# A change to a kernel

A Trainium2 kernel in raw Bass. Each change is traced through the code before it is run; then its result is given, and at the end why.

## The inputs

From the reference program:

~~~python
kernel_name = 'mk_perceiver_d1_seqx_r4_8b0b00'
~~~

The reference program's inputs, by name, type and shape:

~~~text
x: float32 [128, 32, 256]
ctx_1024: float32 [128, 257, 256]
mask_BxSxS2_ff0: float32 [128, 32, 257]
L0_xattn_Wq: float32 [256, 256]
L0_xattn_bq: float32 [256]
L0_xattn_Wk: float32 [256, 256]
L0_xattn_bk: float32 [256]
L0_xattn_Wv: float32 [256, 256]
L0_xattn_bv: float32 [256]
L0_xattn_Wo: float32 [256, 256]
L0_xattn_bo: float32 [256]
L0_attn_W_in: float32 [784, 256]
L0_attn_conv_w: float32 [768, 4]
L0_attn_conv_b: float32 [768]
L0_attn_A_param: float32 [16]
L0_attn_dt_bias: float32 [16]
L0_attn_W_out: float32 [256, 256]
L0_ffn_w_router: float32 [8, 256]
L0_ffn_w_gate: float32 [8, 256, 704]
L0_ffn_w_up: float32 [8, 256, 704]
L0_ffn_w_down: float32 [8, 704, 256]
~~~

## The kernel

This version passes the check below. Parts that the changes do not touch are left out, as marked.

~~~python
import concourse.bass as bass
from concourse import mybir
from contextlib import ExitStack
F32 = mybir.dt.float32
F32R = mybir.dt.float32r
I32 = mybir.dt.int32
U32 = mybir.dt.uint32
ALU = mybir.AluOpType
ACT = mybir.ActivationFunctionType
AX = mybir.AxisListType
P = 128
B, Q, S, D = 128, 32, 257, 256
H, HD = 16, 16
E, F, TOPK = 8, 704, 2
NH = D // P
# ... lines 16 to 18 left out
TOK = B * Q
HG = P // Q
NG = H // HG
# ... lines 22 to 25 left out
NC = 3 * D // P
EPS = 1e-5
FC = (F + P - 1) // P
# ... lines 29 to 36 stand in the diff
TCOL = (E + 1) * TPE
ATANH = [2 * k + 1 for k in range(7, 0, -1)]
PARAMS = dict(wq=NH * D, wk=NH * D, wv=NH * D, wo=NH * D, wdt=NH * H, wout=NH * D,
              wrt=NH * E, bq=NH, bk=NH, bv=NH, bo=D, convw=NC * KC, convb=NC, apar=H, dtb=H)
CONSTS = dict(ident=P, sel=Q, hm=HG, dm=HG, er=D, ep=D, trib=P, tris=P, ones=P, gt=Q, le=Q,
              bm8=P // HD, iota8=E, tok=2 * TOPK, nhalf=1, eps=1)
def columns(widths):
    at, out = 0, {}
# ... lines 45 to 49 left out
CCOL, NCON = columns(CONSTS)
def held(eng, met, *waits):
    for _, value in waits:
        if not isinstance(value, int):
            eng.compute_val(value)
    eng.wait_ge(*met)
    for sem, value in waits:
        at_least(eng, sem, value)
def at_least(eng, sem, value):
    if not isinstance(value, int) or value > 0:
        eng.wait_ge(sem, value)
def perceiver(nc, xd, ctxd, ctxl, maskd, pard, wxbcd, cond, padd, wgd, wud, wdd, outd):
    zbuf = nc.dram_tensor("zbuf", (TOK, D), F32).ap()
    table = nc.dram_tensor("slot_table", (P * TCOL, 4), I32).ap()
    d_high = nc.dram_tensor("d_high", (P, E * FC * D), F32).ap()
    d_low = nc.dram_tensor("d_low", (P, E * FC * D), F32).ap()
    keep = ExitStack()
    with keep:
        con = keep.enter_context(nc.sbuf_tensor("con", [P, NCON], F32))
        wg = keep.enter_context(nc.sbuf_tensor("wg", [P, E, NH, F], F32))
        wu = keep.enter_context(nc.sbuf_tensor("wu", [P, E, NH, F], F32))
        wd = keep.enter_context(nc.sbuf_tensor("wd", [P, E, FC, D], F32R))
# ... lines 72 to 78 stand in the diff
        wd_in = keep.enter_context(nc.semaphore("wd_in"))
        def cst(name):
            a, b = CCOL[name]
            return con[:, a:b]
        attend(nc, xd, ctxd, ctxl, maskd, pard, wxbcd, cond, padd, wgd, wud, wdd, d_high, d_low, zbuf, table, outd, con, cst, wg, wu, wd,
               par, tab, info, tab_in, info_done, w_in, wd_in)
        spare = [par[:, TCOL * 4:], con[:, CCOL["er"][0]:CCOL["tris"][1]]]
# ... lines 86 to 88 left out
def attend(nc, xd, ctxd, ctxl, maskd, pard, wxbcd, cond, padd, wgd, wud, wdd, d_high, d_low, zbuf, table, outd, con, cst, wg, wu, wd,
           par, tab, info, tab_in, info_done, w_in, wd_in):
    own = ExitStack()
    with own:
        def sb(name, shape, dt=F32):
            return own.enter_context(nc.sbuf_tensor(name, shape, dt))
        def ps(name):
            return own.enter_context(nc.psum_tensor(name, [P, 512], F32))
        def sem(name):
# ... lines 98 to 106 stand in the diff
        def halves(name):
            return prm(name).rearrange("p (a n) -> p a n", a=NH)
        wq, wk, wv, wo = (halves(n) for n in ("wq", "wk", "wv", "wo"))
        wdt, wout, wrt = (halves(n) for n in ("wdt", "wout", "wrt"))
        ident, ones = cst("ident"), cst("ones")
        room = wd[:, :, :, :].rearrange("p e c d -> p (e c d)").bitcast(F32)
        used = [0]
        def part(n):
            used[0] += n
            assert used[0] <= E * FC * D
            return room[:, used[0] - n:used[0]]
# ... lines 118 to 139 left out
        raw, raw_hi, raw_lo = part(PIECE), part(PIECE), part(PIECE)
        xt, z1 = part(D), part(D)
# ... lines 142 to 158 left out
        spare = wg[:, :, :, :].rearrange("p e c n -> p (e c n)")
        cut = [0]
# ... lines 161 to 175 left out
        SC = [ps(f"sc{r}") for r in range(NG)]
        PT = ps("pt")
        M = ps("m")
# ... lines 179 to 209 left out
        ynT_ready, ynT_done, y_ready, x2_done = sem("ynT_ready"), sem("ynT_done"), sem("y_ready"), sem("x2_done")
# ... lines 211 to 215 left out
        ranked, rank_done, gate_sum, whole, col_done, row_a, row_b = (
            sem("ranked"), sem("rank_done"), sem("gate_sum"), sem("whole"), sem("col_done"), sem("row_a"), sem("row_b"))
        pay_done, chosen_done = sem("pay_done"), sem("chosen_done")
# ... lines 219 to 225 stand in the diff
            for i in range(4):
                tile(i)
            with eng.Fori(4, NT - 3) as i:
# ... lines 229 to 242 left out
        def _(sp):
            def load_ctx(i, b):
                if not (isinstance(i, int) and i == 0):
                    sp.wait_ge(lo_done, 4 * i + b - 3)
                sp.dma_start(ctx[:, b:b + 1], ctxd[:, bass.ds(4 * i + b, 1), :, :]).then_inc(ctx_in[b], 16)
# ... lines 248 to 254 left out
            def load_x(i):
                if not (isinstance(i, int) and i == 0):
                    sp.wait_ge(z1_done, i)
                sp.dma_start(xt[:, :], xd[bass.ds(P * i, P), :]).then_inc(xt_in, 16)
            def load_residual(j):
                if not (isinstance(j, int) and j == 0):
                    sp.wait_ge(x1_done, j)
                sp.dma_start(xr[:, :], xd[bass.ds(P * j, P), :]).then_inc(xr_in, 16)
            def store_z3(j):
                sp.wait_ge(z3_done, j + 1)
                sp.dma_start(outd[bass.ds(P * j, P), :], x2[:, :]).then_inc(x2_out, 16)
                sp.dma_start(zbuf[bass.ds(P * j, P), :], z3[:, :]).then_inc(z3_out, 16)
# ... lines 267 to 335 left out
        def _(pe):
            def mm(out, lhsT, rhs, start=True, stop=True):
                return nc.tensor.matmul(out, lhsT, rhs, start=start, stop=stop)
# ... lines 339 to 348 left out
            def project_k(i, b):
                n = 4 * i + b
                pe.wait_ge(lo_done, n + 1)
                hi, lo = ctx_hi[:, b % 2], ctx_lo[:, b % 2]
# ... lines 353 to 361 left out
            def project_v(i, b):
                n = 4 * i + b
                hi, lo = ctx_hi[:, b % 2], ctx_lo[:, b % 2]
# ... lines 365 to 593 left out
            turn_z1(1)
            steps(pe, tile)
# ... lines 596 to 603 stand in the diff
            def copy(out, in_, **kw):
                return nc.scalar.activation(out, in_, ACT.Copy, **kw)
# ... lines 606 to 639 left out
            def take2(dst, ready, done, j):
                act.wait_ge(ready, j + 1)
                copy(dst[:, :, :], M2).then_inc(done, 1)
            def take_z1T(i):
                take2(z1T, z1T_ready, z1T_done, i)
            def keep(j):
# ... lines 646 to 648 left out
            def decays(j):
                act.wait_ge(cum_ready, j + 1)
                at_least(act, rn_done, j)
                nc.scalar.activation(dtv[:, 6, :], M[:, 0:H], ACT.Exp).then_inc(ep_done, 1)
                nc.scalar.activation(dtv[:, 7, :], M[:, 0:H], ACT.Exp, scale=-1.0).then_inc(en_done, 1)
# ... lines 654 to 732 left out
        def _(dve):
# ... lines 734 to 814 left out
            def link(ins, j, k):
                ins.then_inc(soft, 1)
                dve.wait_ge(soft, NSOFT * j + k)
# ... lines 818 to 878 left out
            def select_index(j):
                held(dve, (init, 2), (top_done, j + 1))
                V.max_index(mi[:, :], lg[:, 1, :], lg[:, 0, :]).then_inc(index_done, 1)
                V.tensor_tensor(sv[:, 0, 0:1], lg[:, 1, 1:2], lg[:, 1, 0:1], ALU.subtract).then_inc(diff_done, 1)
            def select_number(j):
                dve.wait_ge(index_done, j + 1)
                V.tensor_copy(sv[:, 2, :], mi[:, 0:TOPK]).then_inc(expert_done, 1)
            def select_one_hot(j):
                dve.wait_ge(expert_done, j + 1)
                V.tensor_tensor(oh[:, :, :], cst("iota8").unsqueeze(1).broadcast_to([P, TOPK, E]),
                                sv[:, 2, :].unsqueeze(2).broadcast_to([P, TOPK, E]), ALU.is_equal).then_inc(oh_done, 1)
            def select_both(j):
                dve.wait_ge(oh_done, j + 1)
                at_least(dve, chosen_done, j + 1)
                V.tensor_tensor(lg[:, 2, :], oh[:, 0, :], oh[:, 1, :], ALU.add).then_inc(mm_done, 1)
            def take_ranks(j):
# ... lines 895 to 897 left out
                V.tensor_tensor(chosen[:, :], chosen[:, :], lg[:, 2, :], ALU.add).then_inc(chosen_done, 1)
            def place(j):
                gate = pay[:, :, 2:3].bitcast(F32).rearrange("p k c -> p (k c)")
                dve.wait_ge(ranked, j + 1)
                V.tensor_reduce(sv[:, 3, :], ohr[:, :, :], AX.X, ALU.add).then_inc(rank_done, 1)
                dve.wait_ge(gate_e, j + 1)
                V.tensor_scalar(sv[:, 4, 0:1], sv[:, 1, 0:1], 1.0, None, ALU.add).then_inc(gate_sum, 1)
                dve.wait_ge(rank_done, j + 1)
                V.tensor_copy(ri[:, 0, :], sv[:, 3, :]).then_inc(whole, 1)
                V.tensor_scalar(sv[:, 5, :], sv[:, 3, :], float(TCOL), None, ALU.mult).then_inc(row_a, 1)
# ... lines 908 to 917 left out
                V.tensor_copy(pay[:, :, 0:2], tokf[:, :].rearrange("p (k c) -> p k c", k=TOPK)).then_inc(pay_done, 1)
                dve.wait_ge(pay_done, 5 * j + 2)
                V.tensor_tensor(gate[:, 1:2], gate[:, 0:1], sv[:, 1, 0:1], ALU.mult).then_inc(pay_done, 1)
                V.tensor_scalar(tokf[:, :], tokf[:, :], float(P), None, ALU.add).then_inc(pay_done, 1)
                dve.wait_ge(col_done, j + 1)
                dve.wait_ge(row_b, j + 1)
                V.scalar_tensor_tensor(ri[:, 2, :], ri[:, 1, :], 1.0 - P * TCOL, sv[:, 6, :], ALU.mult, ALU.add
# ... lines 925 to 950 stand in the diff
                    k[0] += 1
                    ins.then_inc(ssd_dve, 1)
                    dve.wait_ge(ssd_dve, k[0])
                dve.wait_ge(ssd_pe, 1)
                link(V.memset(xp[:, :, 0:KC - 1], 0.0))
                link(V.tensor_copy(xp[:, :, KC - 1:], M[:, 0:NC * Q].rearrange("p (c l) -> p c l", c=NC)))
# ... lines 957 to 1082 left out
        def _(pool):
            G = nc.gpsimd
# ... lines 1085 to 1130 left out
            def piece_low(k):
                pool.wait_ge(raw_high, k + 1)
                at_least(pool, raw_out, 32 * k)
                G.tensor_tensor(raw_lo.bitcast(F32R), raw, raw_hi, ALU.subtract).then_inc(raw_low, 1)
# ... lines 1135 to 1172 left out
def experts(nc, zbuf, outd, cst, spare, wg, wu, wd, d_low, tab, info, tab_in, info_done, w_in, wd_in):
    own = ExitStack()
    with own:
        def sb(name, shape, dt=F32):
            return own.enter_context(nc.sbuf_tensor(name, shape, dt))
# ... lines 1178 to 1218 stand in the diff
            body(2, 0)
            with eng.Fori(3, NSLOT - 2, 2) as t:
                body(t, 1)
                body(t + 1, 0)
            body(NSLOT - 2, 1)
# ... lines 1224 to 1237 stand in the diff
            with sp.Fori(3, NSLOT, 2) as t:
                load_low(t, 1)
                load_low(t + 1, 0)
        @block.tensor
# ... lines 1242 to 1266 stand in the diff
                    for c in range(NH):
                        last = product(bank[:, f, 0:FH], [z[:, s, c, :] for z in zT],
# ... lines 1269 to 1294 stand in the diff
                    turn_z(t + 1, 1 - s)
# ... lines 1296 to 1337 stand in the diff
                if not last:
                    split_gate(t + 1, 1 - s)
                silu(t)
                if not last:
                    take_z(t + 1, 1 - s)
                    split_up(t + 1)
                if not first:
# ... lines 1345 to 1353 stand in the diff
        @block.vector
        def _(dve):
# ... lines 1356 to 1382 stand in the diff
                if not last:
                    split_gate(t + 1, 1 - s)
                    take_z(t + 1, 1 - s)
                gate_up(t)
# ... lines 1387 to 1425 stand in the diff
            with pool.Fori(3, NSLOT - 2, 2) as t:
                body(t, 1)
# ... lines 1428 to 1436 stand in the diff
    from concourse.bass_utils import run_bass_kernel_spmd as run
    a = {k: np.asarray(v) for k, v in inputs.items()}
    def rows(w):
        return np.ascontiguousarray(w.reshape(-1, P, w.shape[1]).transpose(1, 0, 2)).reshape(P, -1)
# ... lines 1441 to 1460 left out
    con = np.concatenate([const[n].astype(f32) for n in CONSTS], axis=1)
# ... lines 1462 to 1470 left out
    arrays = dict(x=a["x"].reshape(TOK, D), ctx=ctxT, ctx_last=ctxT[:, :, :, LAST].transpose(0, 2, 1),
                  mask=a["mask_BxSxS2_ff0"], par=par, wxbc=rows(w_in[:, :3 * D]).reshape(P, NH, 3 * D),
                  con=con, pad=pad.reshape(P, -1),
                  wg=cols(a["L0_ffn_w_gate"]), wu=cols(a["L0_ffn_w_up"]), wd=cols(down))
# ... lines 1475 to 1481 left out
~~~

## The check

Each version is built for the chip and then run in the instruction-level simulator with its race detector on. The run must end, and the outputs must be finite and agree with the reference within bounds. A version can fail by a data race, a semaphore race, a deadlock, NaN or inf, wrong values, a read of memory that it has not written, or a refusal by the build. The simulator fills memory that was never written with NaN and refuses most reads of bytes that still belong to an earlier tile. The race detector takes semaphore waits and drains, with what follows from them, as order. Queue order serves between TensorE's matmuls and transposes, except in the row-tile case below; on another engine it does not order a compute instruction's write after an earlier compute instruction's read, whatever the distance. It also counts as data races, when nothing orders them, two engines on one PSUM bank and 32-partition quadrant, reads included; two matmuls from different row tiles of one tiling mode into one bank and quadrant; and two Pool instructions in which different Q7 cores both read or both write the same 16 partitions, the cores being counted from each operand's start partition. A wait on an engine's compute instruction covers its earlier compute instructions. Most reads of SBUF or PSUM bytes last written under another tensor's name are refused, padding included.

## Change 1, to the kernel above

~~~diff
--- before.py
+++ after.py
@@ -29,8 +29,10 @@
 FL = F - (FC - 1) * P
 DV = 4
 FH = F // 2
-NSLOT = (TOK * TOPK + E * (P - 1)) // P
-assert NSLOT % 2 == 1
+NPAIR = (TOK * TOPK // P - E) // 2
+NSLOT = (TOK * TOPK + E * (P - 1)) // P - 2 * NPAIR
+NTILE = NPAIR + NSLOT
+assert NSLOT % 2 == 1 and NPAIR % 2 == 0 and NTILE <= P and 2 * FL == P
 PIECE = 2 * D
 PIECES = E * FC * D // PIECE
 TPE = TOK // P
@@ -72,7 +74,7 @@
         par = keep.enter_context(nc.sbuf_tensor("par", [P, NPAR], F32))
         tab = par[:, 0:TCOL * 4].bitcast(I32).rearrange("p (n c) -> p n c", c=4)
         assert TCOL * 4 <= 3 * NH * D
-        info = keep.enter_context(nc.sbuf_tensor("info", [P, 2, NSLOT + 1], I32))
+        info = keep.enter_context(nc.sbuf_tensor("info", [P, 2, NTILE + 1], I32))
         tab_in = keep.enter_context(nc.semaphore("tab_in"))
         info_done = keep.enter_context(nc.semaphore("info_done"))
         w_in = keep.enter_context(nc.semaphore("w_in"))
@@ -98,9 +100,15 @@
             return own.enter_context(nc.semaphore(name))
         chosen = sb("chosen", [P, E])
         cnt = sb("cnt", [P, 2, E])
-        cnti = sb("cnti", [P, E], I32)
-        past = sb("past", [P, 2, E])
-        tl = sb("tl", [P, 5])
+        cnti = sb("cnti", [P, 2, E], I32)
+        cum = sb("cum", [P, 2, E])
+        most = sb("most", [P, E + 1])
+        taken = sb("taken", [P, E + 1])
+        rest = sb("rest", [P, E])
+        jump = sb("jump", [P, 3, E])
+        past = sb("past", [P, 4, E])
+        base = sb("base", [P, 1])
+        tl = sb("tl", [P, 8])
         def prm(name):
             a, b = PCOL[name]
             return par[:, a:b]
@@ -219,7 +227,7 @@
         ssd_pe, ssd_act, ssd_dve = sem("ssd_pe"), sem("ssd_act"), sem("ssd_dve")
         init, soft_sum, soft_max = sem("init"), sem("soft_sum"), sem("soft_max")
         NSOFT = len(ATANH) + 6
-        PLAN = 10
+        PLAN = 25
         cnt_ready, plan, plan_ready = sem("cnt_ready"), sem("plan"), sem("plan_ready")
         block = own.enter_context(nc.Block(no_gpsimd_drain=True))
         def steps(eng, tile):
@@ -596,8 +604,8 @@
             pe.wait_ge(chosen_done, NT + 1)
             mm(M[:, 0:E], ones, chosen[:, :]).then_inc(cnt_ready, 1)
             pe.wait_ge(plan, PLAN)
-            for k in range(2):
-                last = mm(M[0:1, (k + 1) * P:(k + 2) * P], tl[:, 3 + k:4 + k], ident)
+            for k in range(4):
+                last = mm(SC[0][0:1, k * P:(k + 1) * P], tl[:, 4 + k:5 + k], ident)
             last.then_inc(plan_ready, 1)
         @block.scalar
         def _(act):
@@ -925,26 +933,44 @@
                                        ).then_inc(pay_done, 1)
             def plan_tiles():
                 k = [0]
-                def link(ins):
+                def step(ins, then=0):
                     k[0] += 1
                     ins.then_inc(plan, 1)
-                    if k[0] < PLAN:
-                        dve.wait_ge(plan, k[0])
+                    if then:
+                        dve.wait_ge(plan, then)
                 number = cst("tok")[:, 0:1]
+                tiles_e, pairs_e = cnt[:, 0, :], cnt[:, 1, :]
+                step(V.memset(most[:, 0:1], 0.0))
+                step(V.memset(taken[:, E:E + 1], 0.0))
                 dve.wait_ge(cnt_ready, 1)
-                link(V.tensor_scalar(cnti[:, :], M[:, 0:E], float(P - 1), None, ALU.add))
-                link(V.tensor_scalar(cnti[:, :], cnti[:, :], P.bit_length() - 1, None, ALU.logical_shift_right))
-                link(V.tensor_copy(cnt[:, 0, :], cnti[:, :]))
-                link(V.tensor_tensor_scan(cnt[:, 1, :], ones[:, 0:E], cnt[:, 0, :], 0.0, ALU.mult, ALU.add))
-                link(V.tensor_scalar(past[:, 0, :], cnt[:, 1, :], number, None, ALU.is_le))
-                link(V.tensor_tensor(past[:, 1, :], past[:, 0, :], cnt[:, 0, :], ALU.mult))
-                link(V.tensor_reduce(tl[:, 0:2], past[:, :, :], AX.X, ALU.add))
-                link(V.tensor_tensor(tl[:, 2:3], number, tl[:, 1:2], ALU.subtract))
-                link(V.scalar_tensor_tensor(tl[:, 3:4], tl[:, 0:1], float(TPE), tl[:, 2:3], ALU.mult, ALU.add))
-                link(V.tensor_scalar(tl[:, 4:5], tl[:, 0:1], float(E - 1), None, ALU.min))
+                step(V.tensor_scalar(cnti[:, 0, :], M[:, 0:E], float(P - 1), None, ALU.add), 3)
+                step(V.tensor_scalar(cnti[:, 0, :], cnti[:, 0, :], P.bit_length() - 1, None, ALU.logical_shift_right), 4)
+                step(V.tensor_scalar(cnti[:, 1, :], cnti[:, 0, :], 1, None, ALU.logical_shift_right))
+                step(V.tensor_copy(tiles_e, cnti[:, 0, :]), 5)
+                step(V.tensor_copy(pairs_e, cnti[:, 1, :]), 7)
+                step(V.tensor_tensor_scan(cum[:, 0, :], ones[:, 0:E], pairs_e, 0.0, ALU.mult, ALU.add))
+                step(V.tensor_scalar(jump[:, 0, :], pairs_e, -2.0, float(TPE), ALU.mult, ALU.add), 8)
+                step(V.tensor_scalar(most[:, 1:E + 1], cum[:, 0, :], float(NPAIR), None, ALU.min))
+                step(V.tensor_scalar(past[:, 0, :], cum[:, 0, :], number, None, ALU.is_le), 10)
+                step(V.tensor_tensor(taken[:, 0:E], most[:, 1:E + 1], most[:, 0:E], ALU.subtract), 11)
+                step(V.tensor_tensor(past[:, 1, :], past[:, 0, :], jump[:, 0, :], ALU.mult), 12)
+                step(V.scalar_tensor_tensor(rest[:, :], taken[:, 0:E], -2.0, tiles_e, ALU.mult, ALU.add))
+                step(V.tensor_tensor(jump[:, 1, :], taken[:, 1:E + 1], taken[:, 0:E], ALU.subtract), 14)
+                step(V.tensor_tensor_scan(cum[:, 1, :], ones[:, 0:E], rest[:, :], 0.0, ALU.mult, ALU.add), 15)
+                step(V.scalar_tensor_tensor(jump[:, 2, :], jump[:, 1, :], 2.0, rest[:, :], ALU.mult, ALU.subtract))
+                step(V.scalar_tensor_tensor(base[:, :], taken[:, 0:1], 2.0, number, ALU.mult, ALU.add), 16)
+                step(V.tensor_scalar(past[:, 2, :], cum[:, 1, :], number, None, ALU.is_le), 19)
+                step(V.scalar_tensor_tensor(past[:, 3, :], jump[:, 2, :], float(TPE), past[:, 2, :], ALU.add, ALU.mult), 20)
+                step(V.tensor_reduce(tl[:, 0:4], past[:, :, :], AX.X, ALU.add), 21)
+                step(V.scalar_tensor_tensor(tl[:, 4:5], number, 2.0, tl[:, 1:2], ALU.mult, ALU.add))
+                step(V.tensor_scalar(tl[:, 5:6], tl[:, 0:1], float(E - 1), None, ALU.min))
+                step(V.tensor_tensor(tl[:, 6:7], tl[:, 3:4], base[:, :], ALU.add))
+                step(V.tensor_scalar(tl[:, 7:8], tl[:, 2:3], float(E - 1), None, ALU.min))
+                assert k[0] == PLAN
                 dve.wait_ge(plan_ready, 1)
-                V.tensor_copy(info[0:1, :, :], M[0:1, P:3 * P].rearrange("p (k n) -> p k n", k=2)[:, :, 0:NSLOT + 1]
-                              ).then_inc(info_done, 1)
+                rows = SC[0][0:1, :].rearrange("p (k n) -> p k n", k=4)
+                V.tensor_copy(info[0:1, :, 0:NPAIR], rows[:, 0:2, 0:NPAIR]).then_inc(info_done, 1)
+                V.tensor_copy(info[0:1, :, NPAIR:NTILE], rows[:, 2:4, 0:NSLOT]).then_inc(info_done, 1)
             def ssd():
                 k = [0]
                 def link(ins):
@@ -1178,41 +1204,84 @@
         def sem(name):
             return own.enter_context(nc.semaphore(name))
         ident = cst("ident")
-        gi = sb("gi", [P, 2, 4], I32)
-        oi = sb("oi", [P, 2, 4], I32)
-        zg, sg, yb = (spare[0][:, at:at + 2 * n].rearrange("p (s n) -> p s n", s=2)
-                      for at, n in ((0, D), (2 * D, FH), (2 * D + F, D)))
+        F2 = 2 * P
+        FULL = FC - 1
+        GU = 2 * FULL * P + 2 * FL
+        SPLIT_A, SPLIT_B = 2, 4
+        ZW, HK, WW = 2 * NH * F2, 2 * (FC + 2) * F2, 2 * NH * GU
+        places = dict(w=WW, z0=ZW, z1=ZW, x=768, ht=HK, dl=FC * D)
+        begin, at = {}, 0
+        for name, n in places.items():
+            begin[name] = at
+            at += n
+        room = sb("room", [P, at], F32R)
+        def part(name, skip, n):
+            return room[:, begin[name] + skip:begin[name] + skip + n]
+        def cut(name, skip, *shapes):
+            out = []
+            for shape in shapes:
+                n = 1
+                for k in shape:
+                    n *= k
+                names = " ".join("abcd"[:len(shape)])
+                sizes = {"abcd"[k]: shape[k] for k in range(len(shape))}
+                out.append(part(name, skip, n).rearrange(f"p ({names}) -> p {names}", **sizes))
+                skip += n
+            return out
+        gi, oi = sb("gi", [P, 2, 2, 4], I32), sb("oi", [P, 2, 2, 4], I32)
+        gi1, oi1 = sb("gi1", [P, 2, 4], I32), sb("oi1", [P, 2, 4], I32)
+        w2 = cut("w", 0, (NH, GU), (NH, GU))
+        zT2 = [cut(f"z{s}", 0, (NH, F2), (NH, F2)) for s in range(2)]
+        hT2 = cut("ht", 0, (FC + 2, F2), (FC + 2, F2))
+        dl2, = cut("dl", 0, (FC, D))
+        zg2 = spare[0][:, 0:4 * D].rearrange("p (s h n) -> p s h n", s=2, h=2)
+        sg2 = spare[1][:, 0:F2]
+        hf = [spare[1][:, F2:2 * F2], spare[1][:, 2 * F2:3 * F2]]
+        yb2 = spare[0][:, 2 * D + F + 52:2 * D + F + 52 + 2 * D].rearrange("p (h n) -> p h n", h=2)
+        zg, sg, yb = (spare[0][:, o:o + 2 * n].rearrange("p (s n) -> p s n", s=2)
+                      for o, n in ((0, D), (2 * D, FH), (2 * D + F, D)))
         hb = spare[1][:, 0:FC * P]
-        assert spare[1].shape[1] >= FC * P
-        zT = [sb(f"zT_{h}", [P, 2, NH, P], F32R) for h in ("hi", "lo")]
-        hT = [sb(f"hT_{h}", [P, FC, P], F32R) for h in ("hi", "lo")]
-        dl = sb("dl", [P, 2, FC, D], F32R)
-        gw = [sb(f"gw_{h}", [P, 2, NH, F], F32R) for h in ("hi", "lo")]
-        uw = [sb(f"uw_{h}", [P, NH, F], F32R) for h in ("hi", "lo")]
-        GB = own.enter_context(nc.psum_tensor("gate_p", [P, 2, 512], F32))
-        UB = own.enter_context(nc.psum_tensor("up_p", [P, 2, 512], F32))
-        HB = [own.enter_context(nc.psum_tensor(f"ht_p{k}", [P, 512], F32)) for k in range(2)]
-        YB = own.enter_context(nc.psum_tensor("y_p", [P, 512], F32))
-        ZB = own.enter_context(nc.psum_tensor("z_p", [P, 512], F32))
+        assert spare[1].shape[1] >= FC * P and spare[0].shape[1] >= 4 * D + F + 52
+        g0, u1 = cut("w", 0, (2, NH, F), (2, NH, F))
+        g1, hT = cut("x", 2 * F2, (2, NH, F), (2, FC, P))
+        gw = [[g0[:, h], g1[:, h]] for h in range(2)]
+        uw = [u1[:, h] for h in range(2)]
+        zT = cut("z0", 0, (2, NH, P), (2, NH, P))
+        dl = cut("z1", 0, (FC, D)) + cut("dl", 0, (FC, D))
+        ALL = own.enter_context(nc.psum_tensor("all_p", [P, 8, 512], F32))
+        G2, Y2, Z2 = [ALL[:, k, :] for k in range(3)], [ALL[:, 3 + k, 0:D] for k in range(2)], ALL[:, 5, :]
+        GB, UB = ALL[:, 0:2, :], ALL[:, 6:8, :]
+        HB, YB, ZB = [ALL[:, 2, :], ALL[:, 3, :]], ALL[:, 4, :], ALL[:, 5, :]
         gi_done, oi_done = sem("gi_done"), sem("oi_done")
         zg_in = [sem(f"zg_in{s}") for s in range(2)]
+        z_ready, z_high, z_done = sem("z_ready"), sem("z_high"), sem("z_done")
+        a_high, a_low, b_high, b_low = sem("a_high"), sem("a_low"), sem("b_high"), sem("b_low")
+        gu_ready, sg_done, hf_done, h_high, h_low = (sem("gu_ready"), sem("sg_done"), sem("hf_done"), sem("h_high"),
+                                                     sem("h_low"))
+        dl2_in, yp_ready, yp_done = sem("dl2_in"), sem("yp_ready"), sem("yp_done")
         y_out = sem("y_out")
-        zT_ready, zT_done = sem("zT_ready"), sem("zT_done")
-        g_ready, u_ready, silu_done, h_done = sem("g_ready"), sem("u_ready"), sem("silu_done"), sem("h_done")
-        hT_ready, zT_high, blank = sem("hT_ready"), sem("zT_high"), sem("blank")
-        hT_high, hT_done = sem("hT_high"), sem("hT_done")
-        dl_in = [sem(f"dl_in{s}") for s in range(2)]
-        gw_high, gw_done = sem("gw_high"), sem("gw_done")
-        uw_high, uw_done = sem("uw_high"), sem("uw_done")
-        y_ready, y_done = sem("y_ready"), sem("y_done")
+        u_ready, hT_ready, blank = sem("u_ready"), sem("hT_ready"), sem("blank")
+        dl_in = [sem("dl_in"), dl2_in]
+        CHUNKS, OUTS, Z_ROWS = FC * NPAIR, 2 * NPAIR, 16 * NPAIR
+        LOWS = [0, 16 * NPAIR]
         block = own.enter_context(nc.Block(no_gpsimd_drain=True))
+        def pair_expert(p):
+            return info[0:1, 1, bass.ds(p, 1)]
         def expert_of(t):
-            return info[0:1, 1, bass.ds(t, 1)]
+            return info[0:1, 1, bass.ds(t + NPAIR, 1)]
         def of(w, e, *at):
             one = w[:, bass.ds(e, 1)]
             return one[(slice(None), slice(None), *at)].rearrange("p o c n -> p (o c n)")
         def flat(part):
             return part.rearrange("p c n -> p (c n)")
+        def pairs(eng, body):
+            body(0, 0)
+            body(1, 1)
+            with eng.Fori(2, NPAIR - 2, 2) as p:
+                body(p, 0)
+                body(p + 1, 1)
+            body(NPAIR - 2, 0)
+            body(NPAIR - 1, 1)
         def tiles(eng, body):
             body(0, 0, first=True)
             body(1, 1)
@@ -1224,14 +1293,42 @@
             body(NSLOT - 1, 0, last=True)
         def turn(t, s):
             return t // 2 if isinstance(t, int) else (t - s) // 2
+        def final(p):
+            return isinstance(p, int) and p == NPAIR - 1
+        def full_chunks(w, e, side, first, last):
+            raw = w[:, bass.ds(e, 1), :, first * P:last * P].rearrange("p o c (k n) -> p (o c) k n", n=P)
+            halves = [h[:, :, 2 * first * P:2 * last * P].rearrange("p c (k s n) -> p c k s n", s=2, n=P)[:, :, :, side, :]
+                      for h in w2]
+            return raw, halves
+        def short_chunk(w, e, side):
+            o = 2 * FULL * P + side * FL
+            return (w[:, bass.ds(e, 1), :, FULL * P:F].rearrange("p o c n -> p (o c) n"), [h[:, :, o:o + FL] for h in w2])
+        def slot(s, k):
+            return 2 * s + k if k < 2 else k + 2
+        def rows_of(k):
+            return slice(0, FL if k == FULL else P)
         @block.sync
         def _(sp):
+            def load_pair(p):
+                e = nc.sync.value_load(pair_expert(p), min_val=0, max_val=E - 1)
+                at_least(sp, yp_ready, 2 * p)
+                sp.dma_start(flat(dl2).bitcast(F32).unsqueeze(1),
+                             d_low.rearrange("p (e n) -> p e n", e=E)[:, bass.ds(e, 1)]).then_inc(dl2_in, 16)
             def load_low(t, s):
                 e = nc.sync.value_load(expert_of(t), min_val=0, max_val=E - 1)
-                at_least(sp, y_ready, t - 1)
-                sp.dma_start(dl[:, s].rearrange("p c n -> p (c n)").bitcast(F32).unsqueeze(1),
+                if isinstance(t, int) and t == 0:
+                    sp.wait_ge(gu_ready, CHUNKS)
+                if isinstance(t, int) and t == 1:
+                    sp.wait_ge(yp_ready, OUTS)
+                if not (isinstance(t, int) and t < 2):
+                    sp.wait_ge(yp_ready, t + OUTS - 1)
+                sp.dma_start(flat(dl[s]).bitcast(F32).unsqueeze(1),
                              d_low.rearrange("p (e n) -> p e n", e=E)[:, bass.ds(e, 1)]).then_inc(dl_in[s], 16)
             sp.wait_ge(info_done, 1)
+            load_pair(0)
+            with sp.Fori(1, NPAIR) as p:
+                load_pair(p)
+            sp.wait_ge(info_done, 2)
             load_low(0, 0)
             load_low(1, 1)
             load_low(2, 0)
@@ -1242,25 +1339,76 @@
         def _(pe):
             def mm(out, lhsT, rhs, start=True, stop=True):
                 return nc.tensor.matmul(out, lhsT, rhs, start=start, stop=stop)
+            def turn_pair(p, s):
+                pe.wait_ge(zg_in[s], 32 * (turn(p, s) + 1))
+                at_least(pe, z_done, p)
+                for a in range(NH):
+                    for h in range(2):
+                        o = a * F2 + h * P
+                        last = nc.tensor.transpose(Z2[:, o:o + P], zg2[:, s, h, a * P:(a + 1) * P], ident)
+                last.then_inc(z_ready, 1)
             def turn_z(t, s):
-                pe.wait_ge(zg_in[s], 16 * (t // 2 + 1) if isinstance(t, int) else 16 * ((t - s) // 2 + 1))
-                at_least(pe, zT_done, t)
+                pe.wait_ge(zg_in[s], 16 * (turn(t, s) + 1) + Z_ROWS)
+                pe.wait_ge(z_done, t + NPAIR)
                 for a in range(NH):
                     last = nc.tensor.transpose(ZB[:, a * P:(a + 1) * P], zg[:, s, a * P:(a + 1) * P], ident)
-                last.then_inc(zT_ready, 1)
+                last.then_inc(z_ready, 1)
+            def chunk(p, s, k):
+                if k == 0:
+                    pe.wait_ge(z_done, p + 1)
+                    pe.wait_ge(a_low, SPLIT_A * (p + 1))
+                if k == 2:
+                    pe.wait_ge(b_low, SPLIT_B * p + 2)
+                if k == FULL:
+                    pe.wait_ge(b_low, SPLIT_B * (p + 1))
+                at_least(pe, hf_done, FC * p + k - 2)
+                (zh, zl), (wh, wl) = zT2[s], w2
+                for side in range(1 if k == FULL else 2):
+                    o = 2 * k * P + side * P
+                    for c in range(NH):
+                        for j, (w, z) in enumerate(((wh, zh), (wh, zl), (wl, zh))):
+                            last = mm(G2[k % 3][:, side * F2:(side + 1) * F2], w[:, c, o:o + P], z[:, c, :],
+                                      c == 0 and j == 0, c == NH - 1 and j == 2)
+                last.then_inc(gu_ready, 1)
+            def down_pair(p, s):
+                e = nc.tensor.value_load(pair_expert(p), min_val=0, max_val=E - 1)
+                pe.wait_ge(h_low, FC * (p + 1))
+                pe.wait_ge(dl2_in, 16 * (p + 1))
+                for h in range(2):
+                    at_least(pe, yp_done, 2 * p + h - 1)
+                    for c in range(FC):
+                        r, at = rows_of(c), slot(s, c)
+                        hh, hl = (x[r, at, h * P:(h + 1) * P] for x in hT2)
+                        wh, wl = wd[r, bass.ds(e, 1), c, :].rearrange("p o n -> p (o n)"), dl2[r, c, :]
+                        for j, (a, b) in enumerate(((hh, wh), (hh, wl), (hl, wh))):
+                            last = mm(Y2[h], a, b, c == 0 and j == 0, c == FC - 1 and j == 2)
+                    last.then_inc(yp_ready, 1)
+            def body2(p, s):
+                chunk(p, s, 0)
+                chunk(p, s, 1)
+                if not (isinstance(p, int) and p == 0):
+                    down_pair(p - 1, 1 - s)
+                if final(p):
+                    turn_z(0, 0)
+                else:
+                    turn_pair(p + 1, 1 - s)
+                for k in range(2, FC):
+                    chunk(p, s, k)
             def product(out, x, w, first, last):
                 (xh, xl), (wh, wl) = x, w
                 for k, (a, b) in enumerate(((xh, wh), (xh, wl), (xl, wh))):
                     ins = mm(out, a, b, first and k == 0, last and k == 2)
                 return ins
             def gate(t, s):
-                pe.wait_ge(zT_done, t + 1)
-                pe.wait_ge(gw_done, t + 1)
-                at_least(pe, silu_done, t)
-                inner(GB, s, [w[:, s] for w in gw]).then_inc(g_ready, 1)
+                if isinstance(t, int) and t == 0:
+                    pe.wait_ge(hf_done, CHUNKS)
+                pe.wait_ge(z_done, t + NPAIR + 1)
+                pe.wait_ge(a_low, t + SPLIT_A * NPAIR + 1)
+                pe.wait_ge(sg_done, t + CHUNKS)
+                inner(GB, s, [w[s] for w in gw]).then_inc(gu_ready, 1)
             def up(t, s):
-                pe.wait_ge(uw_done, t + 1)
-                at_least(pe, h_done, t)
+                pe.wait_ge(b_low, t + SPLIT_B * NPAIR + 1)
+                pe.wait_ge(hf_done, t + CHUNKS)
                 inner(UB, s, uw).then_inc(u_ready, 1)
             def inner(bank, s, w):
                 for f in range(2):
@@ -1269,26 +1417,26 @@
                                        [p[:, c, f * FH:(f + 1) * FH] for p in w], c == 0, c == NH - 1)
                 return last
             def turn_h(t):
-                pe.wait_ge(h_done, t + 1)
+                if isinstance(t, int) and t == 0:
+                    pe.wait_ge(yp_done, OUTS)
+                pe.wait_ge(hf_done, t + CHUNKS + 1)
                 for k in range(2):
-                    at_least(pe, hT_done, 2 * t)
+                    pe.wait_ge(h_low, 2 * t + CHUNKS)
                     for c in range(4 * k, min(4 * k + 4, FC)):
                         last = nc.tensor.transpose(HB[k][:, (c % 4) * P:(c % 4 + 1) * P], hb[:, c * P:(c + 1) * P], ident)
                     last.then_inc(hT_ready, 1)
             def down(t, s):
                 e = nc.tensor.value_load(expert_of(t), min_val=0, max_val=E - 1)
-                pe.wait_ge(hT_done, 2 * t + 2)
-                pe.wait_ge(dl_in[s], 16 * (turn(t, s) + 1))
-                at_least(pe, y_done, t)
+                pe.wait_ge(h_low, 2 * t + CHUNKS + 2)
+                pe.wait_ge(dl_in[s], 16 * (turn(t, s) + 1) + LOWS[s])
+                pe.wait_ge(yp_done, t + OUTS)
                 for c in range(FC):
-                    last = product(YB[:, 0:D], [h[:, c, :] for h in hT],
-                                   (wd[:, bass.ds(e, 1), c, :].rearrange("p o n -> p (o n)"), dl[:, s, c, :]),
+                    last = product(YB[:, 0:D], [hT[:, h, c, :] for h in range(2)],
+                                   (wd[:, bass.ds(e, 1), c, :].rearrange("p o n -> p (o n)"), dl[s][:, c, :]),
                                    c == 0, c == FC - 1)
-                last.then_inc(y_ready, 1)
+                last.then_inc(yp_ready, 1)
             def body(t, s, first=False, last=False):
-                if first:
-                    turn_z(t, s)
-                else:
+                if not first:
                     turn_h(t - 1)
                 gate(t, s)
                 if not last:
@@ -1296,42 +1444,120 @@
                 up(t, s)
                 if not first:
                     down(t - 1, 1 - s)
+            turn_pair(0, 0)
             pe.wait_ge(wd_in, 16 * E)
+            pairs(pe, body2)
+            down_pair(NPAIR - 1, 1)
+            pe.wait_ge(info_done, 2)
             pe.wait_ge(blank, 1)
             tiles(pe, body)
             turn_h(NSLOT - 1)
             down(NSLOT - 1, 0)
         @block.scalar
         def _(act):
-            def silu(t):
-                act.wait_ge(g_ready, t + 1)
-                at_least(act, h_done, t)
-                nc.scalar.activation(sg[:, :, :], GB[:, :, 0:FH], ACT.Silu).then_inc(silu_done, 1)
             def high(dst, src, done):
                 nc.scalar.activation(dst, src, ACT.Copy).then_inc(done, 1)
+            def high_a(p):
+                e = nc.scalar.value_load(pair_expert(p), min_val=0, max_val=E - 1)
+                if not (isinstance(p, int) and p == 0):
+                    act.wait_ge(gu_ready, FC * p - FC + 2)
+                for side, w in enumerate((wg, wu)):
+                    raw, halves = full_chunks(w, e, side, 0, 2)
+                    high(halves[0], raw, a_high)
+            def high_b(p, side):
+                e = nc.scalar.value_load(pair_expert(p), min_val=0, max_val=E - 1)
+                at_least(act, gu_ready, FC * p)
+                raw, halves = full_chunks((wg, wu)[side], e, side, 2, FULL)
+                high(halves[0], raw, b_high)
+            def high_short(p):
+                e = nc.scalar.value_load(pair_expert(p), min_val=0, max_val=E - 1)
+                at_least(act, gu_ready, FC * p)
+                for side, w in enumerate((wg, wu)):
+                    raw, halves = short_chunk(w, e, side)
+                    high(halves[0], raw, b_high)
+            def high_z(p, s):
+                act.wait_ge(z_ready, p + 1)
+                if not (isinstance(p, int) and p < 2):
+                    act.wait_ge(gu_ready, FC * (p - 1))
+                high(flat(zT2[s][0]), Z2, z_high)
+            def silu2(p, k):
+                r = rows_of(k)
+                act.wait_ge(gu_ready, FC * p + k + 1)
+                at_least(act, hf_done, FC * p + k)
+                nc.scalar.activation(sg2[r, :], G2[k % 3][r, 0:F2], ACT.Silu).then_inc(sg_done, 1)
+            def high_h(p, s, k):
+                r = rows_of(k)
+                act.wait_ge(hf_done, FC * p + k + 1)
+                if k < 2:
+                    if not (isinstance(p, int) and p < 2):
+                        act.wait_ge(yp_ready, 2 * p - 2)
+                else:
+                    at_least(act, yp_ready, 2 * p)
+                high(hT2[0][r, slot(s, k), :], hf[k % 2][r, :], h_high)
+            def take_y2(p, s, h):
+                act.wait_ge(yp_ready, 2 * p + h + 1)
+                act.wait_ge(oi_done, p + 1)
+                if not (isinstance(p, int) and p == 0):
+                    act.wait_ge(y_out, 16 * (2 * p + h - 1))
+                nc.scalar.activation(yb2[:, h, :], Y2[h], ACT.Copy, scale=oi[:, s, h, 2:3].bitcast(F32)
+                                     ).then_inc(yp_done, 1)
+            def body2(p, s):
+                begun = not (isinstance(p, int) and p == 0)
+                if begun:
+                    silu2(p - 1, FULL)
+                    high_h(p - 1, 1 - s, FULL)
+                high_b(p, 0)
+                silu2(p, 0)
+                high_b(p, 1)
+                high_h(p, s, 0)
+                silu2(p, 1)
+                high_short(p)
+                high_h(p, s, 1)
+                if not final(p):
+                    high_a(p + 1)
+                if begun:
+                    take_y2(p - 1, 1 - s, 0)
+                    take_y2(p - 1, 1 - s, 1)
+                if final(p):
+                    take_z(0, 0)
+                else:
+                    high_z(p + 1, 1 - s)
+                for k in range(2, FULL):
+                    silu2(p, k)
+                    high_h(p, s, k)
+            def silu(t):
+                act.wait_ge(gu_ready, t + CHUNKS + 1)
+                act.wait_ge(hf_done, t + CHUNKS)
+                nc.scalar.activation(sg[:, :, :], GB[:, :, 0:FH], ACT.Silu).then_inc(sg_done, 1)
             def take_z(t, s):
-                act.wait_ge(zT_ready, t + 1)
+                act.wait_ge(z_ready, t + NPAIR + 1)
+                if isinstance(t, int) and t == 0:
+                    act.wait_ge(gu_ready, CHUNKS - FC)
                 at_least(act, u_ready, t - 1)
-                high(flat(zT[0][:, s]), ZB[:, 0:NH * P], zT_high)
+                high(flat(zT[0][:, s]), ZB[:, 0:NH * P], z_high)
             def split_gate(t, s):
                 e = nc.scalar.value_load(expert_of(t), min_val=0, max_val=E - 1)
-                at_least(act, g_ready, t - 1)
-                high(flat(gw[0][:, s]), of(wg, e), gw_high)
+                if isinstance(t, int) and t == 1:
+                    act.wait_ge(yp_ready, OUTS)
+                act.wait_ge(gu_ready, CHUNKS if isinstance(t, int) and t < 2 else t + CHUNKS - 1)
+                high(flat(gw[0][s]), of(wg, e), a_high)
             def split_up(t):
                 e = nc.scalar.value_load(expert_of(t), min_val=0, max_val=E - 1)
                 at_least(act, u_ready, t)
-                high(flat(uw[0][:, :, :]), of(wu, e), uw_high)
+                high(flat(uw[0]), of(wu, e), b_high)
             def take_h(t):
-                at_least(act, y_ready, t)
+                act.wait_ge(yp_ready, t + OUTS)
                 act.wait_ge(hT_ready, 2 * t + 1)
-                high(flat(hT[0][:, 0:4, :]), HB[0][:, :], hT_high)
+                high(flat(hT[:, 0, 0:4, :]), HB[0][:, :], h_high)
                 act.wait_ge(hT_ready, 2 * t + 2)
-                high(flat(hT[0][:, 4:FC, :]), HB[1][:, 0:2 * P], hT_high)
+                high(flat(hT[:, 0, 4:FC, :]), HB[1][:, 0:2 * P], h_high)
             def take_y(t, s):
-                act.wait_ge(y_ready, t + 1)
-                act.wait_ge(oi_done, t + 1)
-                nc.scalar.activation(yb[:, s, :], YB[:, 0:D], ACT.Copy, scale=oi[:, s, 2:3].bitcast(F32)
-                                     ).then_inc(y_done, 1)
+                act.wait_ge(yp_ready, t + OUTS + 1)
+                act.wait_ge(oi_done, t + NPAIR + 1)
+                if isinstance(t, int) and t == 0:
+                    act.wait_ge(y_out, 16 * OUTS)
+                nc.scalar.activation(yb[:, s, :], YB[:, 0:D], ACT.Copy, scale=oi1[:, s, 2:3].bitcast(F32)
+                                     ).then_inc(yp_done, 1)
             def body(t, s, first=False, last=False):
                 if not first:
                     take_h(t - 1)
@@ -1345,9 +1571,16 @@
                     take_y(t - 1, 1 - s)
             act.wait_ge(info_done, 1)
             act.wait_ge(w_in, 16 * 2 * E)
+            high_a(0)
+            high_z(0, 0)
+            pairs(act, body2)
+            silu2(NPAIR - 1, FULL)
+            high_h(NPAIR - 1, 1, FULL)
+            act.wait_ge(info_done, 2)
             split_gate(0, 0)
-            take_z(0, 0)
             split_up(0)
+            take_y2(NPAIR - 1, 1, 0)
+            take_y2(NPAIR - 1, 1, 1)
             tiles(act, body)
             take_h(NSLOT - 1)
             take_y(NSLOT - 1, 0)
@@ -1356,27 +1589,77 @@
             V = nc.vector
             def low(dst, src, hi, done):
                 V.tensor_tensor(dst, src, hi.bitcast(F32), ALU.subtract).then_inc(done, 1)
+            def low_a(p):
+                e = V.value_load(pair_expert(p), min_val=0, max_val=E - 1)
+                for side, w in enumerate((wg, wu)):
+                    raw, halves = full_chunks(w, e, side, 0, 2)
+                    dve.wait_ge(a_high, SPLIT_A * p + side + 1)
+                    low(halves[1], raw, halves[0], a_low)
+            def low_b(p, side):
+                e = V.value_load(pair_expert(p), min_val=0, max_val=E - 1)
+                raw, halves = full_chunks((wg, wu)[side], e, side, 2, FULL)
+                dve.wait_ge(b_high, SPLIT_B * p + side + 1)
+                low(halves[1], raw, halves[0], b_low)
+            def low_short(p):
+                e = V.value_load(pair_expert(p), min_val=0, max_val=E - 1)
+                for side, w in enumerate((wg, wu)):
+                    raw, halves = short_chunk(w, e, side)
+                    dve.wait_ge(b_high, SPLIT_B * p + side + 3)
+                    low(halves[1], raw, halves[0], b_low)
+            def low_z(p, s):
+                dve.wait_ge(z_high, p + 1)
+                low(flat(zT2[s][1]), Z2, flat(zT2[s][0]), z_done)
+            def gate_up2(p, k):
+                r = rows_of(k)
+                dve.wait_ge(sg_done, FC * p + k + 1)
+                up_at = G2[k % 3][FL:P, 0:F2] if k == FULL else G2[k % 3][:, F2:2 * F2]
+                V.tensor_tensor(hf[k % 2][r, :], sg2[r, :], up_at, ALU.mult).then_inc(hf_done, 1)
+            def low_h(p, s, k):
+                r = rows_of(k)
+                dve.wait_ge(h_high, FC * p + k + 1)
+                low(hT2[1][r, slot(s, k), :], hf[k % 2][r, :], hT2[0][r, slot(s, k), :], h_low)
+            def body2(p, s):
+                begun = not (isinstance(p, int) and p == 0)
+                if begun:
+                    gate_up2(p - 1, FULL)
+                    low_h(p - 1, 1 - s, FULL)
+                low_b(p, 0)
+                gate_up2(p, 0)
+                low_b(p, 1)
+                low_h(p, s, 0)
+                gate_up2(p, 1)
+                low_short(p)
+                low_h(p, s, 1)
+                if not final(p):
+                    low_a(p + 1)
+                if final(p):
+                    take_z(0, 0)
+                else:
+                    low_z(p + 1, 1 - s)
+                for k in range(2, FULL):
+                    gate_up2(p, k)
+                    low_h(p, s, k)
             def split_gate(t, s):
                 e = V.value_load(expert_of(t), min_val=0, max_val=E - 1)
-                dve.wait_ge(gw_high, t + 1)
-                low(flat(gw[1][:, s]), of(wg, e), flat(gw[0][:, s]), gw_done)
+                dve.wait_ge(a_high, t + SPLIT_A * NPAIR + 1)
+                low(flat(gw[1][s]), of(wg, e), flat(gw[0][s]), a_low)
             def split_up(t):
                 e = V.value_load(expert_of(t), min_val=0, max_val=E - 1)
-                dve.wait_ge(uw_high, t + 1)
-                low(flat(uw[1][:, :, :]), of(wu, e), flat(uw[0][:, :, :]), uw_done)
+                dve.wait_ge(b_high, t + SPLIT_B * NPAIR + 1)
+                low(flat(uw[1]), of(wu, e), flat(uw[0]), b_low)
             def take_z(t, s):
-                dve.wait_ge(zT_high, t + 1)
-                low(flat(zT[1][:, s]), ZB[:, 0:NH * P], flat(zT[0][:, s]), zT_done)
+                dve.wait_ge(z_high, t + NPAIR + 1)
+                low(flat(zT[1][:, s]), ZB[:, 0:NH * P], flat(zT[0][:, s]), z_done)
             def gate_up(t):
-                dve.wait_ge(silu_done, t + 1)
+                dve.wait_ge(sg_done, t + CHUNKS + 1)
                 dve.wait_ge(u_ready, t + 1)
                 at_least(dve, hT_ready, 2 * t)
                 V.tensor_tensor(hb[:, 0:F].rearrange("p (f n) -> p f n", f=2), sg[:, :, :], UB[:, :, 0:FH], ALU.mult
-                                ).then_inc(h_done, 1)
+                                ).then_inc(hf_done, 1)
             def take_h(t):
-                dve.wait_ge(hT_high, 2 * t + 2)
-                low(flat(hT[1][:, 0:4, :]), HB[0][:, :], flat(hT[0][:, 0:4, :]), hT_done)
-                low(flat(hT[1][:, 4:FC, :]), HB[1][:, 0:2 * P], flat(hT[0][:, 4:FC, :]), hT_done)
+                dve.wait_ge(h_high, 2 * t + CHUNKS + 2)
+                low(flat(hT[:, 1, 0:4, :]), HB[0][:, :], flat(hT[:, 0, 0:4, :]), h_low)
+                low(flat(hT[:, 1, 4:FC, :]), HB[1][:, 0:2 * P], flat(hT[:, 0, 4:FC, :]), h_low)
             def body(t, s, first=False, last=False):
                 if not first:
                     take_h(t - 1)
@@ -1387,39 +1670,75 @@
                 if not last:
                     split_up(t + 1)
             dve.wait_ge(info_done, 1)
+            low_a(0)
+            low_z(0, 0)
+            pairs(dve, body2)
+            gate_up2(NPAIR - 1, FULL)
+            low_h(NPAIR - 1, 1, FULL)
+            dve.wait_ge(h_low, CHUNKS)
             V.memset(hb[:, F:FC * P], 0.0).then_inc(blank, 1)
             split_gate(0, 0)
-            take_z(0, 0)
             split_up(0)
             tiles(dve, body)
             take_h(NSLOT - 1)
         @block.gpsimd
         def _(pool):
             G = nc.gpsimd
+            def pair_owners(dst, p, done):
+                col = G.value_load(info[0:1, 0, bass.ds(p, 1)], min_val=0, max_val=TCOL - 2)
+                G.tensor_copy(dst, tab[:, bass.ds(col, 2), :]).then_inc(done, 1)
+            def gather_pair(p, s):
+                if not (isinstance(p, int) and p < 2):
+                    pool.wait_ge(z_ready, p - 1)
+                pair_owners(gi[:, s], p, gi_done)
+                held(pool, (tab_in, 16), (gi_done, p + 1))
+                for h in range(2):
+                    G.indirect_dma_start(zg2[:, s, h, :], None, zbuf[:, :],
+                                         bass.IndirectOffsetOnAxis(gi[:, s, h, 0:1].bitcast(U32), 0)).then_inc(zg_in[s], 16)
+            def scatter_pair(p, s):
+                for h in range(2):
+                    held(pool, (tab_in, 16), (oi_done, p + 1), (yp_done, 2 * p + h + 1), (y_out, 16 * (2 * p + h)))
+                    G.indirect_dma_start(outd[:, :], bass.IndirectOffsetOnAxis(oi[:, s, h, 1:2].bitcast(U32), 0),
+                                         yb2[:, h, :], None, compute_op=ALU.add).then_inc(y_out, 16)
+            def body2(p, s):
+                if not (isinstance(p, int) and p >= NPAIR - 2):
+                    gather_pair(p + 2, s)
+                if isinstance(p, int) and p == NPAIR - 1:
+                    pool.wait_ge(info_done, 2)
+                    pool.wait_ge(z_ready, NPAIR - 1)
+                    gather(0, 0)
+                    gather(1, 1)
+                if not (isinstance(p, int) and p == 0):
+                    pair_owners(oi[:, 1 - s], p - 1, oi_done)
+                    scatter_pair(p - 1, 1 - s)
             def owners(dst, t, done):
-                col = G.value_load(info[0:1, 0, bass.ds(t, 1)], min_val=0, max_val=TCOL - 1)
+                col = G.value_load(info[0:1, 0, bass.ds(t + NPAIR, 1)], min_val=0, max_val=TCOL - 1)
                 G.tensor_copy(dst.unsqueeze(1), tab[:, bass.ds(col, 1), :]).then_inc(done, 1)
             def gather(t, s):
-                at_least(pool, zT_ready, t - 1)
-                owners(gi[:, s, :], t, gi_done)
-                held(pool, (tab_in, 16), (gi_done, t + 1))
+                if not (isinstance(t, int) and t < 2):
+                    pool.wait_ge(z_ready, t + NPAIR - 1)
+                owners(gi1[:, s, :], t, gi_done)
+                held(pool, (tab_in, 16), (gi_done, t + NPAIR + 1))
                 G.indirect_dma_start(zg[:, s, :], None, zbuf[:, :],
-                                     bass.IndirectOffsetOnAxis(gi[:, s, 0:1].bitcast(U32), 0)).then_inc(zg_in[s], 16)
+                                     bass.IndirectOffsetOnAxis(gi1[:, s, 0:1].bitcast(U32), 0)).then_inc(zg_in[s], 16)
             def scatter(t, s):
-                held(pool, (tab_in, 16), (oi_done, t + 1), (y_done, t + 1), (y_out, 16 * t))
-                G.indirect_dma_start(outd[:, :], bass.IndirectOffsetOnAxis(oi[:, s, 1:2].bitcast(U32), 0),
+                held(pool, (tab_in, 16), (oi_done, t + NPAIR + 1), (yp_done, t + OUTS + 1), (y_out, 16 * t + 16 * OUTS))
+                G.indirect_dma_start(outd[:, :], bass.IndirectOffsetOnAxis(oi1[:, s, 1:2].bitcast(U32), 0),
                                      yb[:, s, :], None, compute_op=ALU.add).then_inc(y_out, 16)
             def body(t, s, first=False, last=False):
                 if not first:
-                    owners(oi[:, 1 - s, :], t - 1, oi_done)
+                    owners(oi1[:, 1 - s, :], t - 1, oi_done)
                 if not last:
                     gather(t + 2, s)
                 if not first:
                     scatter(t - 1, 1 - s)
             pool.wait_ge(info_done, 1)
             pool.wait_ge(tab_in, 16)
-            gather(0, 0)
-            gather(1, 1)
+            gather_pair(0, 0)
+            gather_pair(1, 1)
+            pairs(pool, body2)
+            pair_owners(oi[:, 1], NPAIR - 1, oi_done)
+            scatter_pair(NPAIR - 1, 1)
             body(0, 0, first=True)
             body(1, 1)
             body(2, 0)
@@ -1428,9 +1747,9 @@
                 body(t + 1, 0)
             body(NSLOT - 2, 1, last=True)
             body(NSLOT - 1, 0, last=True)
-            owners(oi[:, 0, :], NSLOT - 1, oi_done)
+            owners(oi1[:, 0, :], NSLOT - 1, oi_done)
             scatter(NSLOT - 1, 0)
-            pool.wait_ge(y_out, 16 * NSLOT)
+            pool.wait_ge(y_out, 16 * (NSLOT + OUTS))
 def kernel(**inputs):
     import numpy as np
     import concourse.bacc as bacc
~~~

### Trace

1. The diff in order.
 - Constants: NPAIR = (64-8)//2 = 28, NSLOT = 71-56 = 15, NTILE = 43. `info` shrinks from 72 to 44 columns per row.
 - attend: new `cum`, `most`, `taken`, `rest`, `jump`, `base`; `cnti`, `past`, `tl` grow; PLAN = 25; the plan transposes go to bank SC[0]; two `info_done` increments.
 - experts memory: one `room` tile with aliased parts, `ALL` over 8 PSUM banks, aliased `spare` slices, `gi`/`oi` plus `gi1`/`oi1`. CHUNKS = 168, OUTS = 56, Z_ROWS = 448.
 - sync: `load_pair`, shifted `load_low`. PE, ACT, DVE: a pair phase before the tiles, counts shifted. Pool: pair gathers and scatters, then the old tiles, with `zg_in`, `y_out`, `gi_done`, `oi_done` shared.

2. Plan order. The steps number 2 memsets, then 3 to 25, so the assertion holds. `cnti[:,1]` is step 5 and is read at step 7 after wait 5. Scan 8 follows wait 7; `taken` 12 is read at 14 after wait 12; `jump[:,1]` 15 is read at 17 after wait 15; `past[:,2]` 19 and `past[:,3]` 20 have their own waits; the reduce 21 precedes 22 to 25 by wait 21. Closed.

3. Plan values. Pair column = 2p + sum over past experts of (32 - 2*pairs), which is e*32 + 2*(p - earlier pairs). Single column = 2*taken[0] + t + sum(32 + 2*(taken[e+1]-taken[e]) - rest[e]), which telescopes to e*32 + 2*taken[e] + offset. With tiles summing to 64..71 and at most 8 odd experts, pairs number at least 28 and the rest at most 15. Rows 0,1 and 2,3 of SC[0] land in `info` 0:28 and 28:43. The earlier users of SC[0] are in left-out lines, so nothing is claimed on them.

4. Space. GU = 1408, so `room` = 5632+1024+1024+768+4096+1536 = 14080 words. The removed tiles are 1024+1536+3072+5632+2816 = 14080 words. The index tiles add 128 bytes and `info` gives back 224. Experts do not grow. The attend growth is a few hundred bytes and its total cannot be formed.

5. Aliases in `room`: g0 and u1 fill w (0:5632); zT is z0 (5632:6656); dl[0] is 6656:8192; g1 is 8192:11008; hT is 11008:12544; dl[1] is dl2. Is each takeover guarded? `split_gate(0)` waits gu_ready 168; `take_z(0)` waits gu_ready 162, the end of pair 26, z0's last reader; `load_low(0)` waits gu_ready 168 for z1; `load_low(1)` and `split_gate(1)` wait yp_ready 56; `take_h` waits yp_ready t+56. All closed.

6. Chunk pipeline. Chunk n = 6p+k writes bank k%3 after hf_done n-2, which is the DVE read of n-3, itself after its silu. `silu2` waits hf_done n for sg2. Could `gate_up2(n)` overwrite hf while `low_h(n-2)` still reads it? Same DVE, so queue order does not serve. sg_done n+1 follows `silu2(n)`, which waited hf_done n, incremented by `gate_up2(n-1)`, issued after `low_h(n-2)`. Closed by `at_least(act, hf_done, FC * p + k)`.

7. Weights and h. `high_a(p)` waits gu_ready 6p-4, the previous chunks 0 and 1; `high_b` waits 6p. PE waits a_low 2(p+1), b_low 4p+2 and 4(p+1). hT2 slots 0..3 alternate by pair and wait yp_ready 2p-2; slots 4..7 wait 2p. `down_pair(p)` waits yp_done 2p+h-1, the same bank's last evacuation. For the short chunk the DVE takes sg2 at partition 0 in SBUF and G2 at partition 64 in PSUM. The Trainium skill (VectorE) restricts two SBUF inputs in different quadrants, and only one is in SBUF here.

8. Output side. `yb2[h]` is rewritten after y_out 16(2p+h-1), the previous scatter of that half. Each scatter waits for all earlier ones, so y_out never has two in flight. `take_y(0)` waits 16*56. The yb2 end is 1780; hb's tail memset waits h_low 168, past the hf reads. Banks 2, 3, 4 pass to HB and YB after hf_done 169, yp_done 56 and yp_done 56. Closed.

9. Gathers, first trips. `gather_pair(0,0)` and `(1,1)` each put two DMAs on their own zg_in[s]; `turn_pair` waits for 32, both. `gather_pair(2,0)` waits z_ready 1, so `turn_pair(0)` has already passed its wait on zg_in[0]. In a middle trip `gather_pair(p)` waits z_ready p-1, meaning pair p-2, the last user of the same semaphore, was consumed. Sound.

10. Gathers, the hand-over. Pair 27 (s = 1) is gathered in Pool's `body2(25)`; it should take zg_in[1] from 416 to 448. `turn_pair(27, 1)` waits `32 * (turn(p, s) + 1)` = 32*14 = 448. Pool's `body2(27)` then does `pool.wait_ge(z_ready, NPAIR - 1)`, i.e. 27, and issues `gather(0, 0)` and `gather(1, 1)`. z_ready 27 means pairs 0..26 were transposed. For memory that is enough: zg covers 0:512, which is zg2 slot 0, last used by pair 26.

11. Is it enough for the semaphore? `gather(1, 1)` adds 16 to zg_in[1], and z_ready would be 28 only after `turn_pair(27, 1)`. With one pair-27 DMA landed, 416+16+16 = 448 also meets the wait while the other pair-27 gather is unfinished. Does another Pool wait order it?
 - `gather(1,1)` skips its z_ready wait as t < 2, and holds on tab_in and gi_done 30, the latter Pool's own count.
 - `scatter_pair(25)` in `body2(26)` waits yp_done 52 from `take_y2(25, 1)`. In ACT's `body2(26)` that precedes `high_z(27)`, and in PE's `body2(26)` `down_pair(25)` precedes `turn_pair(27)`. Neither implies the wait was passed.
 - `info_done` 2 is old, and `scatter_pair(26)` comes after the gathers.
 Nothing orders the increment after the wait. The Trainium skill (DMA) warns that two DMAs in flight on one semaphore can fill each other's count, and that DMAs on one queue do not complete in order. This suspicion stays open as a fault.

12. Remaining counts. `gather(0,0)` on zg_in[0] is clean: z_ready 27 includes `turn_pair(26)`, the last 448 wait there. `load_low(1,1)` reuses dl2_in only after yp_ready 56, so all 28 pair waits have passed, and LOWS[1] = 448 matches. `gather(2,0)` waits z_ready 29, `turn_z(0)`, reachable in PE's `body2(27)`. No circular wait appears: of Pool, `turn_z(0)` needs only gather(0), which Pool reaches after yp_done 52, supplied in `body2(26)`.

13. Weighing. Addresses, plan values and banks close. The open fault is on zg_in[1]: the 448 wait can be met by an increment of `gather(1, 1)` in place of pair 27's. It is a missing order present on every schedule, although normal timing would still give correct data. The forecast is a semaphore race report. The residual doubt is whether the detector counts this increment against the wait.

Verdict before the run: it fails with a semaphore race (chance of passing: 17 in 100).

### Result

The version passed the check.

## Why change 1 passed

A near version failed with a data race:

~~~text
RaceCondition: Single-core race (core 0)
WRITE(con) without proper synchronization with prior op READ(con) which is DVE instruction #4088, but this WRITE is only synchronized with DVE instructions through #4087.
Prior Instruction I-12160 : DVE TensorTensor wait:S[h_high]>=168 out=[dt.float32r@room_set+12288:[[14080, 64], [1, 256]]] in=[dt.float32@con_set+680:[[1150, 64], [1, 256]], dt.float32@room_set+10240:[[14080, 64], [1, 256]]] op=AluOpType.subtract  update:S[h_low]++1
Current Instruction I-12161 : DVE Memset out=[dt.float32@con_set+872:[[1150, 128], [1, 64]]] mode=Const constant=0  update:S[blank]++1
~~~

From that version to this one:

~~~diff
--- before.py
+++ after.py
@@ -1676,4 +1676,5 @@
             gate_up2(NPAIR - 1, FULL)
             low_h(NPAIR - 1, 1, FULL)
+            dve.wait_ge(h_low, CHUNKS)
             V.memset(hb[:, F:FC * P], 0.0).then_inc(blank, 1)
             split_gate(0, 0)
~~~

The tightest buffer reuse is in `spare[1]`. `hf[1]` is columns 512 to 768, and `hb[:, F:FC * P]` is columns 704 to 768. The last pair's `low_h(NPAIR - 1, 1, FULL)` reads `hf[1]` on 64 partitions, then DVE clears the overlapping tail.

The near version lacks only `dve.wait_ge(h_low, CHUNKS)`. Its message names that pair: I-12160 reads `con_set+680` for 256 columns, and I-12161 writes `con_set+872` for 64, so 680 to 936 contains the write. The memset was covered only through DVE #4087, while the read is #4088. The deciding rule is the checker's: DVE queue order does not put a write after an earlier read. The read increments `h_low` to 168 = 6 * 28, so waiting for 168 orders the memset after it.

The shared `zg_in[1]` also holds. `gather_pair(27, 1)` is issued in Pool's `body2(25)`, before `scatter_pair(24)`. In `body2(26)`, `scatter_pair(25)` waits `y_out` 800, then 816, before `gather(1, 1)`. By the Trainium skill on DMA, all 16 engines post a SWDGE increment, as a strongly ordered write that lands after that engine's earlier writes. Pair 27's increments are thus in, and the count is already 448. That the race detector accepts it for this reason is likely; no run isolates it.

On a chip. No chip run of this version is shown, and a pass in the simulator leaves that open.

The trace in hindsight. Step 11 went wrong. It asked whether `gather(1, 1)` could supply part of the 448 while a pair-27 gather was unfinished, and examined only the `yp_done` operand of `scatter_pair(25)`. The same `held` call has `(y_out, 16 * (2 * p + h))`, which gives 800 and 816. Those counts need scatters issued after pair 27's gathers. The step cited the shared-semaphore warning and the lack of queue completion order, but left out the same page's strongly ordered increment and the 16 SWDGE posts.

It also demanded that the new increment come after PE's wait had passed. For this `wait_ge` it is enough that pair 27's own increments have landed first.

Step 13's "missing order present on every schedule" therefore falls, and the passing version does not have the fault it forecast. Step 8 was right that the tail memset waits on `h_low` 168, but gave it half a sentence and did not rank it. The room, alias and column sums of steps 4, 5 and 8 recount correctly.

To carry over. When a new phase reuses a DMA semaphore, read every operand of each intervening wait, including completion counts of later SWDGE DMAs, before calling the increments mixed. When a buffer changes its view between phases, check the last read against the first write even on one DVE queue.
